# Expert down-projection pipelined one pair earlier, and the first two returned-row loads split by tile

A Trainium2 kernel in raw Bass, reviewed for correctness before it was run.

## The reference

~~~python
import numpy as np
import jax
import jax.numpy as jnp
def _softmax(x, axis=-1):
    return jax.nn.softmax(x, axis=axis)
def _gelu(x):
    return jax.nn.gelu(x, approximate=True)
def _silu(x):
    return jax.nn.silu(x)
def _sigmoid(x):
    return jax.nn.sigmoid(x)
def _layernorm(x, axis=-1, eps=1e-05):
    m = jnp.mean(x, axis=axis, keepdims=True)
    v = jnp.var(x, axis=axis, keepdims=True)
    return (x - m) / jnp.sqrt(v + eps)
def _scatter_add(tgt, idx, src, axis=0):
    return tgt.at[idx].add(src)
def _segment_sum(src, seg, n):
    return jax.ops.segment_sum(src, seg, n)
kernel_name = 'mk_xattn_ffn_d1_seqx_r8_1b0d84'
def setup_inputs(seed: int=0):
    np.random.seed(seed)
    _w = jnp.asarray
    def _rec_inputs():
        import jax
        import jax.numpy as jnp
        _rk = jax.random.key(seed)
        x = -0.0005207 + 1.001 * jax.random.normal(jax.random.fold_in(_rk, 1), (64, 64, 256), jnp.float32)
        _lenS = 64 - jax.random.randint(jax.random.fold_in(_rk, 7), (64,), 0, max(1, 64 // 4) + 1, jnp.int32)
        _lenS2 = 64 - jax.random.randint(jax.random.fold_in(_rk, 8), (64,), 0, max(1, 64 // 4) + 1, jnp.int32)
        _ctx_2048P = jax.random.normal(jax.random.fold_in(_rk, 12), (64, 16, 256), jnp.float32)
        _ctx_2048c = jax.random.dirichlet(jax.random.fold_in(_rk, 512), 0.3 * jnp.ones((16,), jnp.float32), (64, 64))
        _ctx_2048t = jnp.einsum('bsk,bkd->bsd', _ctx_2048c, _ctx_2048P)
        _ctx_2048t = _ctx_2048t * jax.lax.rsqrt(jnp.mean(jnp.square(_ctx_2048t)) + 1e-12) * 0.953939
        ctx_2048 = -5.72187e-05 + 0.999849 * (_ctx_2048t + 0.3 * jax.random.normal(jax.random.fold_in(_rk, 612), (64, 64, 256), jnp.float32))
        _validS = jnp.arange(64)[None, :] < _lenS[:, None]
        _validS2 = jnp.arange(64)[None, :] < _lenS2[:, None]
        _causal = jnp.tril(jnp.ones((64, 64), dtype=bool))
        mask_BxSx4224_bf0 = jnp.logical_not(jnp.ones((64, 64, 528), dtype=bool))
        return (x, ctx_2048, mask_BxSx4224_bf0)
    x, ctx_2048, mask_BxSx4224_bf0 = _rec_inputs()
    def _L0_xattn_setup():
        import jax, jax.numpy as jnp
        import numpy as np
        import math
        DIM = 256
        B, Q_LEN, KV_LEN = (8, 128, 512)
        key = jax.random.key(seed)
        ks = jax.random.split(key, 8)
        x = jax.random.normal(ks[0], (B, Q_LEN, DIM), dtype=jnp.float32)
        mask = jnp.zeros((B, Q_LEN, KV_LEN + Q_LEN), dtype=bool)
        k_cache = jax.random.normal(ks[1], (B, KV_LEN, DIM), dtype=jnp.float32)
        v_cache = jax.random.normal(ks[2], (B, KV_LEN, DIM), dtype=jnp.float32)
        scale = 1.0 / math.sqrt(DIM)
        wq = jax.random.normal(ks[3], (DIM, DIM), dtype=jnp.float32) * scale
        wk = jax.random.normal(ks[4], (DIM, DIM), dtype=jnp.float32) * scale
        wv = jax.random.normal(ks[5], (DIM, DIM), dtype=jnp.float32) * scale
        wo = jax.random.normal(ks[6], (DIM, DIM), dtype=jnp.float32) * scale
        return {'x': x, 'mask': mask, 'k_cache': k_cache, 'v_cache': v_cache, 'wq': wq, 'wk': wk, 'wv': wv, 'wo': wo}
    _L0_xattn_all = _L0_xattn_setup()
    _L0_xattn_in = {k: v for k, v in _L0_xattn_all.items() if k in ('wq', 'wk', 'wv', 'wo')}
    del _L0_xattn_all
    def _L0_ffn_setup():
        import jax, jax.numpy as jnp
        import numpy as np
        B, S, H = (1, 128, 256)
        E, F, FS = (32, 96, 512)
        TOP_K = 4
        SCALE = 0.02
        key = jax.random.key(seed)
        ks = jax.random.split(key, 9)
        return {'hidden_states': jax.random.normal(ks[0], (B, S, H), jnp.float32), 'router_weight': jax.random.normal(ks[1], (E, H), jnp.float32) * SCALE, 'w_gate': jax.random.normal(ks[2], (E, H, F), jnp.float32) * SCALE, 'w_up': jax.random.normal(ks[3], (E, H, F), jnp.float32) * SCALE, 'w_down': jax.random.normal(ks[4], (E, F, H), jnp.float32) * SCALE, 'sw_gate': jax.random.normal(ks[5], (H, FS), jnp.float32) * SCALE, 'sw_up': jax.random.normal(ks[6], (H, FS), jnp.float32) * SCALE, 'sw_down': jax.random.normal(ks[7], (FS, H), jnp.float32) * SCALE, 'sgate_w': jax.random.normal(ks[8], (H, 1), jnp.float32) * SCALE}
    _L0_ffn_all = _L0_ffn_setup()
    _L0_ffn_in = {k: v for k, v in _L0_ffn_all.items() if k in ('router_weight', 'w_gate', 'w_up', 'w_down', 'sw_gate', 'sw_up', 'sw_down', 'sgate_w')}
    del _L0_ffn_all
    return {'x': x, 'ctx_2048': ctx_2048, 'mask_BxSx4224_bf0': mask_BxSx4224_bf0, 'L0_xattn_wq': _L0_xattn_in['wq'], 'L0_xattn_wk': _L0_xattn_in['wk'], 'L0_xattn_wv': _L0_xattn_in['wv'], 'L0_xattn_wo': _L0_xattn_in['wo'], 'L0_ffn_router_weight': _L0_ffn_in['router_weight'], 'L0_ffn_w_gate': _L0_ffn_in['w_gate'], 'L0_ffn_w_up': _L0_ffn_in['w_up'], 'L0_ffn_w_down': _L0_ffn_in['w_down'], 'L0_ffn_sw_gate': _L0_ffn_in['sw_gate'], 'L0_ffn_sw_up': _L0_ffn_in['sw_up'], 'L0_ffn_sw_down': _L0_ffn_in['sw_down'], 'L0_ffn_sgate_w': _L0_ffn_in['sgate_w']}
def reference(x, ctx_2048, mask_BxSx4224_bf0, L0_xattn_wq, L0_xattn_wk, L0_xattn_wv, L0_xattn_wo, L0_ffn_router_weight, L0_ffn_w_gate, L0_ffn_w_up, L0_ffn_w_down, L0_ffn_sw_gate, L0_ffn_sw_up, L0_ffn_sw_down, L0_ffn_sgate_w):
    import jax
    import jax.numpy as jnp
    def _L0_xattn_ref(x, mask, k_cache, v_cache, wq, wk, wv, wo):
        import jax, jax.numpy as jnp
        import numpy as np
        import math
        DIM = 256
        B, Q_LEN, KV_LEN = (8, 128, 512)
        q = jnp.einsum('bsd,ed->bse', x, wq)
        k_new = jnp.einsum('bsd,ed->bse', x, wk)
        v_new = jnp.einsum('bsd,ed->bse', x, wv)
        k = jnp.concatenate([k_cache, k_new], axis=1)
        v = jnp.concatenate([v_cache, v_new], axis=1)
        scale = 1.0 / math.sqrt(q.shape[-1])
        scores = jnp.einsum('bqd,bkd->bqk', q, k) * scale
        attn = jax.nn.softmax(scores, axis=-1)
        out = jnp.einsum('bqk,bkd->bqd', attn, v)
        return jnp.einsum('bqd,ed->bqe', out, wo)
    def _L0_ffn_ref(hidden_states, router_weight, w_gate, w_up, w_down, sw_gate, sw_up, sw_down, sgate_w):
        import jax, jax.numpy as jnp
        import numpy as np
        B, S, H = (1, 128, 256)
        E, F, FS = (32, 96, 512)
        TOP_K = 4
        SCALE = 0.02
        b, s, h = hidden_states.shape
        x = hidden_states.reshape(-1, h)
        T = x.shape[0]
        logits = x @ router_weight.T
        probs = jax.nn.softmax(logits.astype(jnp.float32), axis=-1)
        topv, topi = jax.lax.top_k(probs, TOP_K)
        topv = topv / jnp.sum(topv, axis=-1, keepdims=True)
        topv = topv.astype(probs.dtype)
        combine = jnp.zeros((T, E), probs.dtype).at[jnp.arange(T)[:, None], topi].add(topv)
        g = jnp.einsum('th,ehf->etf', x, w_gate)
        u = jnp.einsum('th,ehf->etf', x, w_up)
        act = jax.nn.silu(g) * u
        out = jnp.einsum('te,etf,efh->th', combine, act, w_down)
        shared = jax.nn.silu(x @ sw_gate) * (x @ sw_up) @ sw_down
        out = out + jax.nn.sigmoid(x @ sgate_w) * shared
        return out.reshape(b, s, h)
    x = x + _L0_xattn_ref(_layernorm(x, axis=-1), mask_BxSx4224_bf0, ctx_2048, ctx_2048, L0_xattn_wq, L0_xattn_wk, L0_xattn_wv, L0_xattn_wo)
    x = x + _L0_ffn_ref(_layernorm(x, axis=-1), L0_ffn_router_weight, L0_ffn_w_gate, L0_ffn_w_up, L0_ffn_w_down, L0_ffn_sw_gate, L0_ffn_sw_up, L0_ffn_sw_down, L0_ffn_sgate_w)
    return x
_drawn_inputs = setup_inputs
def setup_inputs(seed=0):
    import zlib
    import numpy as np
    out = dict(_drawn_inputs(seed))
    spreads = {}
    factors = {'L0_ffn_router_weight': 8.0,
     'L0_ffn_w_gate': 8.0,
     'L0_ffn_w_up': 8.0,
     'L0_ffn_w_down': 8.0,
     'L0_ffn_sw_gate': 4.911,
     'L0_ffn_sw_up': 4.829,
     'L0_ffn_sw_down': 4.861,
     'L0_ffn_sgate_w': 8.0}
    for name, (base, spread) in spreads.items():
        noise = np.random.default_rng([zlib.crc32(name.encode()), seed]).standard_normal(out[name].shape)
        drawn = base * np.exp(spread * noise) if base else spread * noise
        out[name] = jnp.asarray(drawn.astype(out[name].dtype))
    for name, factor in factors.items():
        out[name] = (out[name] * factor).astype(out[name].dtype)
    return out
~~~

## The kernel before

This version passed the check below.

Parts that the change does not touch are left out, as marked.

~~~python
from contextlib import ExitStack
import numpy as np
import concourse.bass as bass
from concourse import mybir
ALU = mybir.AluOpType
ACT = mybir.ActivationFunctionType
AXIS = mybir.AxisListType
F32 = mybir.dt.float32
F32R = mybir.dt.float32r
BF16 = mybir.dt.bfloat16
F16 = mybir.dt.float16
I32 = mybir.dt.int32
U32 = mybir.dt.uint32
P = 128
D = 256
DC = D // P
SEQ = 64
EXPERTS = 32
TOP = 4
F = 96
FS = 512
QUARTER = 32
EPS = 1e-5
SCALE = 1.0 / 16.0
ROW = D + 3 * TOP
RING = 6
BLOCK_SCATTERS = 2 * TOP
def build_xattn_moe(nc, x, ctx_t, wq_t, wk_t, wv, wo_t, router_t, w_gate_up, w_down,
                    sw_gate_up, sw_down, sent, returned, out):
    tokens = x.shape[0]
    tiles = tokens // P
    blocks = tiles // 2
    slot_tiles = (tokens * TOP + QUARTER * EXPERTS) // P
    whole_tiles = (tokens * TOP - (P - QUARTER) * EXPERTS) // P
    mixed_tiles = slot_tiles - whole_tiles
    columns = whole_tiles + 4 * mixed_tiles
    pairs = slot_tiles // 2
    groups = tokens // 512
    GT = 4
    FB = FS // P
    EARLY = 4
    SENT_A_STEP = 8
    SPLIT_FROM = 8
    HEADS = 4
    DOWNS = 4
    YR = 4
    FIRST_MIXED = 3
    LEAD = 2 * FIRST_MIXED
    assert blocks >= RING and pairs % 4 == 0 and tokens * TOP == tiles * P * TOP
    assert whole_tiles == LEAD + 3 * mixed_tiles + 2 and EARLY * 512 >= 4 * 2 * DC * F
    x_v = x.rearrange("(t p) d -> p t d", p=P)
    ctx_t_v = ctx_t.rearrange("(c p) t -> p c t", p=P)
    out_v = out.rearrange("(t p) d -> p t d", p=P)
    sent_head = sent[0:EXPERTS * tokens].rearrange("(e r) w -> r e w", r=tokens)[0:P]
    returned_v = returned[P * slot_tiles:P * slot_tiles + tokens * TOP].rearrange("(t p k) d -> p t k d", p=P, k=TOP)
    with ExitStack() as stack:
        def sb(name, shape, dt=F32):
            return stack.enter_context(nc.sbuf_tensor(name, shape, dt))
        def sem(name):
            return stack.enter_context(nc.semaphore(name))
        def under(*parts):
            with ExitStack() as passing:
                return [passing.enter_context(nc.sbuf_tensor(name, [P, words], dt))
                        for name, words, dt in parts]
        def by_chunk(which, n=0):
            return which[:, n * DC * D:(n + 1) * DC * D].rearrange("p (c e) -> p c e", c=DC)
        def by_tile(which, n=0):
            return which[:, n * 2 * D:(n + 1) * 2 * D].rearrange("p (j d) -> p j d", j=2)
        resid = sb("resid", [P, tiles, D])
        (hnt_rounded,) = under(("hnt_rounded", DC * tokens, F32R))
        hnt = sb("hnt", [P, DC, tokens])
# ... lines 72 to 86 left out
        w_dn = arena[0:F, 0:EXPERTS * D].rearrange("f (e d) -> f e d", e=EXPERTS)
        picked = [arena[:, 2048 * n:2048 * n + 2048].rearrange("p (t k d) -> p t k d", t=2, k=TOP)
                  for n in range(YR)]
        xn, xn_r = by_tile(plain, 0), by_tile(plain_r, 0)
        values = [plain[:, 512 * at:512 * at + 1024].rearrange("p (q d) -> p q d", q=4) for at in (1, 7)]
# ... lines 92 to 178 left out
        psum = [stack.enter_context(nc.psum_tensor(f"bank{i}", [P, 512], F32)) for i in range(8)]
# ... lines 180 to 194 left out
        LAST_ORDER = ((0, 0), (0, 2), (1, 0), (1, 2), (0, 1), (0, 3), (1, 1), (1, 3),
                      *((f, t) for t in range(GT) for f in range(2, FB)))
        drain_gates, drain_ups, drain_sums = (b_k, b_t), (b_v, b_s), (b_o, b_q)
        S = {n: sem(n) for n in (
            "consts", "dve_consts", "no_rows", "shared_w", "expert_w", "down_w",
            "x_stats", "x_moments", "log_ready", "rstd_ready", "xn_ready", "xnt_psum", "xnt_ready", "xnt_lo_ready",
            "w_hi_ready", "w_lo_ready", "wvo_psum", "ctxt_hi_ready", "ctxt_lo_ready", "c_psum", "c_ready",
            "q_psum", "qt_ready", "k_psum", "kt_ready", "v_psum", "v_ready",
            "scores_psum", "negmax_ready", "probs_ready", "probst_psum", "probst_ready",
            "o_psum", "rinv_ready", "attended",
            "h_stats_s", "h_moments_s", "hn_ready", "hnt_psum", "hnt_ready",
            "logits_psum", "logits_ready", "numbered", "named_ready", "breath", "top_val_ready", "top_idx_ready",
            "top_diff_ready", "top_exp_ready", "top_sum_ready", "top_inv_ready", "weights_ready",
            "onehot_ready", "chosen_ready", "taken_ready", "pos_psum", "pos_read", "slot_ready",
            "count_psum", "ends_psum", "table_psum", "route_dve", "route_act", "tables_ready",
            "turned_psum", "gt_ready", "worked_psum", "gate_e_ready", "act_e_ready",
            "act_et_ready", "down_ready",
            "gu_copied", "rounded", "ws_hi_ready", "ws_lo_ready", "hn_hi_ready", "hn_lo_ready", "dn_copied_act", "dn_copied_dve",
            "meant_ready", "meant_both_ready", "back_to_ready", "back_ready",
            "sg_psum", "su_psum", "silu_ready", "shared_act", "shared_psum", "unit_psum", "shared_added",
            "pick_step", "first_gates", "fold_step", "out_done")}
        w_in = [sem(f"{w}_in") for w in ("wq", "wk", "wv", "wo", "router")]
        x_in = [sem(f"x_in{u}") for u in range(2)]
        ctxt_in = [sem(f"ctxt_in{u}") for u in range(2)]
        rows_sent = [sem(f"rows_sent{u}") for u in range(RING)]
        tile_in = [sem(f"tile_in{u}") for u in range(RING)]
        down_sent = [sem(f"down_sent{u}") for u in range(DOWNS)]
        picked_in = [sem(f"picked_in{u}") for u in range(YR)]
        AMID, BEHIND = groups, EARLY
        POOL_CONSTS = 16
        IDENT_MADE = 5
        WARMING = 16
        GATED = 2 * GT
        DVE_CONSTS = 2
        MARK = {"padded": 7, "ends": 11, "from": 30, "gate_den": 32}
        def wait(eng, name, count):
            if count > 0:
                eng.wait_ge(S[name], count)
        def drained(n):
            return range(2 * (n - blocks), 2 * (n - blocks) + 2)
        def hnt_bank(n):
            return b_q if n < blocks else b_y
        def there(b):
            return 0 <= b < blocks
        def tile_of(t):
            return resid[:, t, :]
        def group_of(which, g):
            return which[:, :, GT * P * g:GT * P * g + GT * P]
        def hi_of(g):
            if g == 1:
                return hn_hi_drain
            if g == EARLY + 2:
                return logits_rounded[:, :].rearrange("p (c t) -> p c t", c=DC)
            return group_of(hn_lo_all, EARLY - 1) if g in (EARLY, EARLY + 3) else hn_hi[:, :, :]
        def hi_free(g):
            return {0: 0, 1: 0, 2: FB, EARLY: FB * EARLY, EARLY + 2: 0, EARLY + 3: FB * (EARLY + 1)}.get(g, FB * g if g < EARLY else FB * (g - 1))
        def unit_after(pair):
            return None
        def mixed(pair):
            return (pair - FIRST_MIXED) % 2 == 0 and 0 <= (pair - FIRST_MIXED) // 2 < mixed_tiles
        def mixed_until(pair):
            return min(max((pair - FIRST_MIXED) // 2 + 1, 0), mixed_tiles)
        def column_of(pair):
            return 2 * pair + 3 * mixed_until(pair - 1)
        def turned(pair):
            return pair + 4
        def worked(pair):
            return pair + 5 if pair >= 0 else 0
        def tile_loads(pair):
            return sum(5 if mixed(p) else 2 for p in range(pair % RING, pair + 1, RING))
        def quarter(q):
            return slice(QUARTER * q, QUARTER * q + QUARTER)
        def sums_until(g):
            return g - (1 if g > AMID else 0)
        TURNS = ((0, 0, 0, 2), (1, 1, 1, 2), (1, 1, 1, 2), (1, 1, 1, 1))
        assert len(TURNS) == groups - BEHIND and sum(map(sum, TURNS)) == tiles // 2
        def weighed_by(g, f):
            done = sum(map(sum, TURNS[:max(g - BEHIND, 0)]))
            return done + (sum(TURNS[g - BEHIND][:f + 1]) if g >= BEHIND else 0)
        def load_weight(eng, n):
            w, src = list(zip((*w_att, wr[:, :, :]), (wq_t, wk_t, wv, wo_t, router_t)))[n]
            eng.dma_start(w, src.rearrange("(c p) e -> p c e", p=P)).then_inc(w_in[n], 16)
        block = stack.enter_context(nc.Block())
        @block.sync
        def _(sp):
            def load_x(b):
                u, n = b % 2, b // 2
                if n > 0:
                    sp.wait_ge(x_in[u], 16 * n)
                sp.dma_start(resid[:, 2 * b:2 * b + 2, :], x_v[:, 2 * b:2 * b + 2, :]) \
                    .then_inc(x_in[u], 16)
            def load_ctx_t(b):
# ... lines 287 to 296 left out
            for n in range(-2, blocks):
# ... lines 298 to 314 left out
                if n >= 0:
                    for part, made in enumerate(("q_psum", "k_psum", "v_psum")):
                        wait(sp, made, min(n + 2, blocks))
                        e = 3 * (n - HEADS - 1) + part
                        if 0 <= e < EXPERTS:
                            load_expert(e)
# ... lines 321 to 329 left out
            for u in range(RING):
                sp.wait_ge(rows_sent[u], 16 * BLOCK_SCATTERS * len(range(u, blocks, RING)))
            for pair in range(pairs):
                u = pair % RING
                first, size = column_of(pair), QUARTER if mixed(pair) else P
                _, at = nc.values_load_multi_w_load_instructions(
                    tile_row[0:1, first:first + (5 if mixed(pair) else 2)], engines=[mybir.EngineType.SP],
                    min_val=0, max_val=EXPERTS * tokens - size,
                    skip_runtime_bounds_check_because="a tile's first row is a row of an expert's "
                                                      "region, at most its count less a tile on")
                wait(sp, "turned_psum", pair - RING + 1)
                wait(sp, "back_ready", (pair - RING) // 2 + 1)
                for q in range(P // size):
                    sp.dma_start(loaded[size * q:size * q + size, u, 0, :].bitcast(F32), sent[bass.ds(at[q], size), :]) \
                        .then_inc(tile_in[u], 16)
                sp.dma_start(loaded[:, u, 1, :].bitcast(F32), sent[bass.ds(at[P // size], P), :]).then_inc(tile_in[u], 16)
            sp.wait_ge(S["worked_psum"], worked(pairs - 1))
            for u in range(DOWNS):
                sp.wait_ge(down_sent[u], 32 * (pairs // DOWNS))
            for i in range(tiles // 2):
                wait(sp, "pick_step", i - YR + 1)
                sp.dma_start(picked[i % YR], returned_v[:, 2 * i:2 * i + 2, :, :]) \
                    .then_inc(picked_in[i % YR], 16)
            sp.wait_ge(S["pick_step"], tiles // 2)
            for t in range(tiles - GT, tiles):
                sp.wait_ge(S["shared_added"], t + 1)
                sp.dma_start(out_v[:, t, :], tile_of(t)).then_inc(S["out_done"], 16)
            sp.wait_ge(S["out_done"], 16 * (groups - 1 + GT))
        @block.gpsimd
        def _(pool):
            c = S["consts"]
            pool.memset(ident[:, :], 0.0).then_inc(c, 1)
            pool.memset(before[:, :], 1.0).then_inc(c, 1)
            pool.memset(upto[:, :], 1.0).then_inc(c, 1)
            pool.memset(no_row, 0.0).then_inc(c, 1)
            pool.wait_ge(c, 4)
            pool.affine_select(out=ident[:, :], in_=ident[:, :], compare_op=ALU.not_equal, fill=1.0,
                               base=0, pattern=[[-1, P]], channel_multiplier=1).then_inc(c, 1)
            pool.affine_select(out=before[:, :], in_=before[:, :], compare_op=ALU.is_ge, fill=0.0,
                               base=-1, pattern=[[1, P]], channel_multiplier=-1).then_inc(c, 1)
            pool.affine_select(out=upto[:, :], in_=upto[:, :], compare_op=ALU.is_ge, fill=0.0,
# ... lines 371 to 432 left out
        def _(act):
# ... lines 434 to 447 left out
            def shared_silu(g, f):
                wait(act, "shared_psum", sums_until(g))
                wait(act, "sg_psum", FB * g + f + 1)
                act.activation(act_t[:, f, :], gate_banks[f % 2][:, :], ACT.Silu) \
                    .then_inc(S["silu_ready"], 1)
            def drain_silu(part):
                wait(act, "sg_psum", part + 1)
                act.activation(act_t[:, part % FB, :], drain_gates[part % 2][:, :], ACT.Silu) \
                    .then_inc(S["silu_ready"], 1)
# ... lines 457 to 470 left out
            def inverse_roots(n):
                first, last = (0 if there(n + 2) else 1), (2 if there(n - 2) else 1)
                if first < last:
                    wait(act, "x_moments", min(n + 3, blocks))
                    wait(act, "h_moments_s", n - 1)
                    act.activation(log_var[:, 2 * first:2 * last].rearrange("p (w j) -> p w j", j=2),
                                   both_moments[:, first:last, :, 1], ACT.Ln, bias=eps[:, :]) \
                        .then_inc(S["log_ready"], 1)
                    wait(act, "log_ready", n + 3)
                    wait(act, "xn_ready", min(n + 2, blocks))
                    wait(act, "hn_ready", n - 2)
                    act.activation(rstd[:, 2 * first:2 * last], log_var[:, 2 * first:2 * last], ACT.Exp,
# ... lines 483 to 584 left out
            copied_e = {}
            def experts_to_copy(pair):
                first = column_of(pair)
                more = 7 if mixed(pair + 2) else 0
# ... lines 589 to 594 left out
            def copy_gate_up(pair, first=0, end=4):
                if pair == FIRST_MIXED:
                    act.wait_ge(S["su_psum"], FB * (EARLY - 1))
                    act.wait_ge(S["expert_w"], 16 * EXPERTS)
                wait(act, "worked_psum", pair - 1 if pair > FIRST_MIXED else 0)
                for q in range(first, end):
                    last = act.copy(gu_copy[:, q, :, :],
# ... lines 602 to 605 left out
            for g in range(2, EARLY):
                for f in range(FB):
                    shared_silu(g, f)
                    if g == EARLY - 1 and f == 0:
                        act.wait_ge(S["tables_ready"], 9)
                        experts_to_copy(FIRST_MIXED)
                    if g == EARLY - 1 and f in (1, 2):
                        copy_gate_up(FIRST_MIXED, 2 * f - 2, 2 * f)
                split_hn_hi(g + 1)
            split_hn_hi(EARLY + 1)
# ... lines 616 to 621 left out
            def expert_silu(pair):
                wait(act, "turned_psum", turned(pair - 2) if pair > 1 else 0)
                wait(act, "worked_psum", pair + 1)
                act.activation(act_e[pair % 2], gu_views[pair % 2][:, :, 0:F], ACT.Silu) \
                    .then_inc(S["gate_e_ready"], 1)
            def copy_down(pair):
                if pair == FIRST_MIXED:
                    act.wait_ge(S["down_w"], 16)
                wait(act, "worked_psum", worked(pair - 2) if pair > FIRST_MIXED else 0)
                for q in (2, 3):
                    last = act.copy(dn_copy[:, q, :], w_dn[:, bass.ds(copied_e[pair][q], 1), :]
                                    .rearrange("f e d -> f (e d)"))
                last.then_inc(S["dn_copied_act"], 1)
            act.wait_ge(S["tables_ready"], 9)
            expert_gt(0)
            expert_gt(1)
            for pair in range(pairs):
                expert_silu(pair)
                if mixed(pair + 2) and pair + 2 > FIRST_MIXED:
                    copy_gate_up(pair + 2)
                if pair + 2 < pairs:
                    expert_gt(pair + 2)
                if mixed(pair + 3) and pair > 0 and (pair + 3 - FIRST_MIXED) % 4 == 0:
                    experts_to_copy(pair + 3)
                if mixed(pair - 2):
                    copy_down(pair - 2)
                k = unit_after(pair - 1)
                if k is not None and k < 2 * FB and k % 2 == 0:
                    wait(act, "sg_psum", FB * AMID + k // 2 + 1)
                    act.activation(act_t[:, k // 2, :], b_s[:, :], ACT.Silu).then_inc(S["silu_ready"], 1)
            def store(g):
                act.wait_ge(S["pick_step"], GT // 2 * (g + 1))
                act.wait_ge(S["shared_added"], GT * (g + 1))
                act.dma_start(out_v[:, GT * g:GT * (g + 1), :], resid[:, GT * g:GT * (g + 1), :]) \
                    .then_inc(S["out_done"], 16)
            stored = 0
            for g in range(BEHIND, groups):
                for f in range(FB):
                    shared_silu(g, f)
                    if g == BEHIND and f == FB - 1:
                        split_hn_hi(EARLY + 3)
                    if f == FB - 2:
                        while stored < min(g, weighed_by(g - 1, FB - 1) // 2):
                            store(stored)
                            stored += 1
# ... lines 667 to 670 left out
        def _(pe):
# ... lines 672 to 678 left out
            def three_products(out_view, column, stationary, moving, late_sem=None, count=0):
                terms = [(0, 0), (0, 1), (1, 0)] if column else [(0, 0), (1, 0), (0, 1)]
                for n, (s_part, m_part) in enumerate(terms):
                    if n == 2 and late_sem is not None:
                        wait(pe, late_sem, count)
# ... lines 684 to 687 left out
            def shared_products(g, f, bank, first_column, done):
# ... lines 689 to 694 left out
                last = three_products(bank[:, :], False,
                                      lambda part, c: (ws_hi, ws_lo)[part][:, c, at:at + P],
                                      lambda part, c: (hi_of(g), group_of(hn_lo_all, g))[part][:, c, :],
                                      "hn_lo_ready" if first else None, g + 1)
                last.then_inc(S[done], 1)
            def shared_gate(g, f):
# ... lines 701 to 708 left out
            def last_down(g):
                wait(pe, "shared_added", GT * g)
                for f, t in LAST_ORDER:
                    wait(pe, "shared_act", FB * g + (FB - 1 if t % 2 and f < FB - 1 else f + 1))
                    last = pe.matmul(last_banks[t][:, 0:256], act_t[:, f, P * t:P * t + P], ws_d[:, f, :],
                                     start=(f == 0), stop=(f == FB - 1))
# ... lines 715 to 754 left out
            for n in range(-1, blocks + 4):
# ... lines 756 to 771 left out
                if 0 <= n - blocks < FB:
# ... lines 773 to 777 left out
                    for part in drained(n):
                        wait(pe, "silu_ready", part - 1)
                        shared_products(part // FB, part % FB, drain_gates[part % 2], 0, "sg_psum")
                if there(n):
# ... lines 782 to 801 left out
                if there(n - 3):
                    b = n - 3
                    wait(pe, "hn_ready", b + 1)
                    wait(pe, "qt_ready", min(n + 1, blocks))
                    if n >= blocks:
                        wait(pe, "c_ready", blocks)
# ... lines 808 to 814 left out
                if 0 <= n - blocks < FB:
                    wait(pe, "v_ready", blocks)
                    wait(pe, "probs_ready", blocks)
                    for part in drained(n):
                        wait(pe, "shared_act", part - 1)
                        shared_products(part // FB, part % FB, drain_ups[part % 2], FS, "su_psum")
                if there(n + 1):
# ... lines 822 to 897 left out
            def token_tables():
# ... lines 899 to 901 left out
                pe.matmul(new_view, ones_e[:, :], tile_new, start=True, stop=True) \
                    .then_inc(S["table_psum"], 1)
            def expert_transpose(pair, signalled=False):
                u = pair % RING
                pe.wait_ge(tile_in[u], 16 * tile_loads(pair))
# ... lines 907 to 933 left out
            def experts_of(pair):
# ... lines 935 to 940 left out
                return values
            def expert_up(pair, e, signalled=False):
                wait(pe, "gt_ready", pair + 1)
                wait(pe, "act_e_ready", pair - 1)
                view, rows_t = gu_views[pair % 2], gt[pair % 2]
                for s in (1, 0):
                    if s == 0 and mixed(pair):
                        wait(pe, "gu_copied", mixed_until(pair))
                    for c in range(DC):
# ... lines 950 to 954 left out
                        else:
                            last = pe.matmul(view[:, s, :], rows_t[:, s, c, :],
                                             w_gu[:, c, bass.ds(e[s - 2 + len(e)], 1), :]
                                             .rearrange("p e f -> p (e f)"),
                                             start=(c == 0), stop=(c == DC - 1))
                if signalled:
                    last.then_inc(S["worked_psum"], 1)
            def expert_act_transpose(pair):
# ... lines 963 to 967 left out
                last.then_inc(S["turned_psum"], 1)
            def expert_down(pair, e):
                wait(pe, "down_ready", pair - 1)
                wait(pe, "act_et_ready", pair + 1)
                bank, act = down_banks[pair % 2], act_et[pair % 3]
                if mixed(pair):
                    wait(pe, "dn_copied_act", mixed_until(pair))
                    wait(pe, "dn_copied_dve", mixed_until(pair))
                for s in range(2):
                    if s == 0 and mixed(pair):
                        for q in range(4):
                            pe.matmul(bank[quarter(q), 0:D], act[:, 0, quarter(q)], dn_copy[:, q, :],
                                      start=True, stop=True, tile_position=(0, QUARTER * q))
                    else:
                        last = pe.matmul(bank[:, D * s:D * s + D], act[:, s, :],
                                         w_dn[:, bass.ds(e[s - 2 + len(e)], 1), :].rearrange("p e d -> p (e d)"),
                                         start=True, stop=True)
                last.then_inc(S["worked_psum"], 1)
            def shared_unit(k):
# ... lines 987 to 994 left out
                elif k % 2 == 0:
                    wait(pe, "shared_psum", g)
                    wait(pe, "silu_ready", FB * g + f)
                    wait(pe, "shared_act", FB * g + f)
                    shared_products(g, f, b_s, 0, "sg_psum")
                else:
                    wait(pe, "silu_ready", FB * g + f + 1)
                    shared_products(g, f, b_s, FS, "su_psum")
            e = [experts_of(0), experts_of(1)]
            expert_up(0, e[0], signalled=True)
            for pair in range(pairs):
                ahead = pair + 2 < pairs
                if ahead:
                    e.append(experts_of(pair + 2))
                    expert_transpose(pair + 2, signalled=pair == 0)
                if pair == 0:
                    pe.wait_ge(S["shared_added"], GT * EARLY)
                if pair > 0:
                    expert_act_transpose(pair - 1)
                if pair + 1 < pairs:
                    expert_up(pair + 1, e[pair + 1], signalled=pair <= 2)
                if pair > 2:
                    expert_down(pair - 3, e[pair - 3])
                if unit_after(pair) is not None:
                    shared_unit(unit_after(pair))
            expert_act_transpose(pairs - 1)
            expert_down(pairs - 3, e[pairs - 3])
            pe.wait_ge(S["shared_added"], GT * BEHIND)
            shared_gate(BEHIND, 0)
            expert_down(pairs - 2, e[pairs - 2])
            wait(pe, "act_et_ready", pairs)
            shared_gate(BEHIND, 1)
            expert_down(pairs - 1, e[pairs - 1])
            shared_up(BEHIND, 0)
            pe.wait_ge(S["down_ready"], pairs - 1)
            shared_up(BEHIND, 1)
            pe.wait_ge(S["down_ready"], pairs)
            for g in range(BEHIND, groups):
                for f in range(2 if g == BEHIND else 0, FB):
                    shared_gate_up(g, f)
                if g < groups - 1:
                    shared_down(g)
                else:
                    last_down(g)
        @block.vector
        def _(dve):
# ... lines 1041 to 1067 left out
            def split_ws_lo(n):
                wait(dve, "ws_hi_ready", n + 1)
                piece = slice(FS * (n % 2), FS * (n % 2) + FS)
                dve.tensor_tensor(ws_lo[:, n // 2, piece], ws_gu[:, n // 2, piece],
                                  ws_hi[:, n // 2, piece].bitcast(F32), ALU.subtract).then_inc(S["ws_lo_ready"], 1)
# ... lines 1073 to 1077 left out
            def shared_mul(g, f):
                wait(dve, "silu_ready", FB * g + f + 1)
                wait(dve, "su_psum", FB * g + f + 1)
                dve.tensor_tensor(act_t[:, f, :], up_banks[f % 2][:, :], act_t[:, f, :], ALU.mult) \
                    .then_inc(S["shared_act"], 1)
            def drain_mul(part):
                wait(dve, "silu_ready", part + 1)
                wait(dve, "su_psum", part + 1)
                place = act_t[:, part % FB, :]
                dve.tensor_tensor(place, drain_ups[part % 2][:, :], place, ALU.mult) \
# ... lines 1088 to 1109 left out
            def weights_sum(b):
                wait(dve, "top_exp_ready", b + 1)
                wait(dve, "weights_ready", b)
                dve.tensor_reduce(top_sum[:, b % 2, :], top_exp[:, b % 2, :, :], AXIS.X,
                                  ALU.add).then_inc(S["top_sum_ready"], 1)
            def weights_inverse(b):
                wait(dve, "top_sum_ready", b + 1)
# ... lines 1117 to 1123 left out
            for n in range(-2, blocks + 5):
# ... lines 1125 to 1160 left out
                if there(n - 5):
                    b = n - 5
                    whole = [P, 2, TOP, EXPERTS]
                    wait(dve, "slot_ready", b)
                    wait(dve, "logits_ready", min(b + 2, blocks))
                    wait(dve, "pos_psum", b + 1)
                    dve.tensor_tensor(slot_prod[:, :, :, :], onehot[:, :, :, :],
# ... lines 1168 to 1196 left out
                if there(n - 5):
                    b = n - 5
                    wait(dve, "pos_read", b + 1)
                    with nc.allow_low_precision(reason="one whole number and zeros"):
                        dve.tensor_reduce(slot[:, 2 * b:2 * b + 2, :], slot_prod[:, :, :, :], AXIS.X,
                                          ALU.add).then_inc(S["slot_ready"], 1)
                if there(n - 5):
                    weights(n - 5)
# ... lines 1205 to 1234 left out
                if there(n - 4):
                    b = n - 4
                    wait(dve, "onehot_ready", b + 1)
                    with nc.allow_low_precision(reason="sums of 0 and 1, exact in float16"):
                        dve.tensor_reduce(chosen[b % 2][:, :, :],
                                          onehot[:, :, :, :].rearrange("p t k e -> p t e k"),
                                          AXIS.X, ALU.add).then_inc(S["chosen_ready"], 1)
                if there(n - 1):
                    wait(dve, "probs_ready", n)
# ... lines 1244 to 1246 left out
                if there(n - 4):
# ... lines 1248 to 1250 left out
                    dve.tensor_tensor(taken[b % 2][:, 1, :], taken[b % 2][:, 0, :],
                                      chosen[b % 2][:, 0, :], ALU.add).then_inc(S["taken_ready"], 1)
                    wait(dve, "taken_ready", 2 * b + 1)
                    dve.tensor_tensor(taken[(b + 1) % 2][:, 0, :], taken[b % 2][:, 1, :],
                                      chosen[b % 2][:, 1, :], ALU.add).then_inc(S["taken_ready"], 1)
                if 0 <= n - SPLIT_FROM - 1 < 2 * DC:
                    split_ws_lo(n - SPLIT_FROM - 1)
# ... lines 1258 to 1401 left out
            def expert_act_copy(pair):
                wait(dve, "worked_psum", worked(pair - 3))
                wait(dve, "turned_psum", turned(pair))
                dve.tensor_copy(act_et[pair % 3].rearrange("p s q -> p (s q)"),
                                act_banks[pair % 2][0:F, 0:2 * P]) \
                    .then_inc(S["act_et_ready"], 1)
            def expert_down_copy(pair):
                u = pair % DOWNS
                if pair >= DOWNS:
# ... lines 1411 to 1417 left out
            def back_of(half, step):
# ... lines 1419 to 1436 left out
                if step == 2:
                    wait(dve, "meant_both_ready", half + 1)
                    dve.tensor_reduce(back_to[:, half % 4, :, :], meant_both[:, :, :, :], AXIS.X, ALU.add) \
                        .then_inc(S["back_to_ready"], 1)
                if step == 3:
# ... lines 1442 to 1445 left out
            def unit_add(t):
                wait(dve, "unit_psum", t + 1)
                tile = tile_of(GT * AMID + t)
                dve.scalar_tensor_tensor(tile, b_s[:, 0:256], shared_gate[:, GT * AMID + t:GT * AMID + t + 1],
                                         tile, ALU.mult, ALU.add).then_inc(S["shared_added"], 1)
            copied_e = {}
            def experts_to_copy(pair):
                first = column_of(pair)
                more = 7 if mixed(pair + 2) else 0
                _, values = nc.values_load_multi_w_load_instructions(
                    tile_expert[0:1, first:first + 2 + more], engines=[mybir.EngineType.DVE],
                    min_val=0, max_val=EXPERTS - 1,
                    skip_runtime_bounds_check_because="a tile's first row over the rows of a region "
                                                      "is the number of an expert")
                copied_e[pair], copied_e[pair + 2] = values[0:2], values[7:9]
            def copy_down(pair):
                if pair == FIRST_MIXED:
                    dve.wait_ge(S["down_w"], 16)
                wait(dve, "worked_psum", worked(pair - 2) if pair > FIRST_MIXED else 0)
                for q in (0, 1):
                    last = dve.tensor_copy(dn_copy[:, q, :], w_dn[:, bass.ds(copied_e[pair][q], 1), :]
                                           .rearrange("f e d -> f (e d)"))
                last.then_inc(S["dn_copied_dve"], 1)
            for pair in range(pairs):
                expert_act(pair)
                if pair % 2 == 0:
                    back_of(pair // 2, 0)
                if pair > 3:
                    expert_down_copy(pair - 4)
                if pair % 2 == 0:
                    back_of(pair // 2, 1)
                if pair > 0:
                    expert_act_copy(pair - 1)
                if pair % 2 == 0:
                    back_of(pair // 2, 2)
                    back_of(pair // 2, 3)
                if mixed(pair - 2):
                    if (pair - 2 - FIRST_MIXED) % 4 == 0:
                        experts_to_copy(pair - 2)
                    copy_down(pair - 2)
                k = unit_after(pair - 1)
                if k is not None and k < 2 * FB and k % 2 == 1:
                    f = k // 2
                    wait(dve, "silu_ready", FB * AMID + f + 1)
                    wait(dve, "su_psum", FB * AMID + f + 1)
                    dve.tensor_tensor(act_t[:, f, :], b_s[:, :], act_t[:, f, :], ALU.mult) \
                        .then_inc(S["shared_act"], 1)
                if k is not None and k >= 2 * FB:
                    unit_add(k - 2 * FB)
            expert_down_copy(pairs - 4)
            expert_act_copy(pairs - 1)
            expert_down_copy(pairs - 3)
            expert_down_copy(pairs - 2)
            expert_down_copy(pairs - 1)
            def fold(i, g):
                wait(dve, "shared_added", GT * g)
                dve.wait_ge(picked_in[i % YR], 16 * (i // YR + 1))
                rows_t = picked[i % YR]
                dve.tensor_tensor(rows_t[:, :, 0:2, :], rows_t[:, :, 0:2, :], rows_t[:, :, 2:4, :], ALU.add) \
                    .then_inc(S["fold_step"], 1)
                wait(dve, "fold_step", 2 * i + 1)
                dve.tensor_tensor(rows_t[:, :, 0, :], rows_t[:, :, 0, :], rows_t[:, :, 1, :], ALU.add) \
                    .then_inc(S["fold_step"], 1)
                wait(dve, "fold_step", 2 * i + 2)
                both = resid[:, 2 * i:2 * i + 2, :]
                dve.tensor_tensor(both, both, rows_t[:, :, 0, :], ALU.add).then_inc(S["pick_step"], 1)
            weighed = 0
            for g in range(BEHIND, groups):
                for f in range(FB):
                    shared_mul(g, f)
                    while weighed < weighed_by(g, f):
                        fold(weighed, g)
                        weighed += 1
                wait(dve, "pick_step", weighed)
                shared_add(g)
                if g == BEHIND:
                    split_hn_lo(EARLY + 3)
_OUT = ((64, 64, 256), "float32")
def kernel(x, ctx_2048, mask_BxSx4224_bf0, L0_xattn_wq, L0_xattn_wk, L0_xattn_wv, L0_xattn_wo,
           L0_ffn_router_weight, L0_ffn_w_gate, L0_ffn_w_up, L0_ffn_w_down, L0_ffn_sw_gate,
           L0_ffn_sw_up, L0_ffn_sw_down, L0_ffn_sgate_w):
    import concourse.bacc as bacc
    from concourse.bass_utils import run_bass_kernel_spmd
    def laid(a):
# ... lines 1530 to 1551 left out
    args = {name: nc.dram_tensor(name, a.shape, mybir.dt.from_np(a.dtype), kind="ExternalInput").ap()
            for name, a in arrays.items()}
    tokens = xs.shape[0]
    sent = nc.dram_tensor("sent", (EXPERTS * tokens + P, ROW), F32, kind="Internal").ap()
    returned = nc.dram_tensor("returned", (2 * tokens * TOP + EXPERTS * P, width), F32, kind="Internal").ap()
    out = nc.dram_tensor("out", (tokens, width), F32, kind="ExternalOutput").ap()
# ... lines 1558 to 1561 left out
~~~

## The change

The expert loop ran each pair's down product three trips behind its start. The change runs it two trips behind, and moves the PSUM evacuation and the mixed-pair weight copies forward with it. One signalled `expert_up` is dropped and `worked()` is re-based to match. In the tail, the first `HALVED` = 2 loads of returned rows are each split into two one-tile DMAs, so the fold on VectorE can start on the first tile while the second is still arriving.

~~~diff
--- before.py
+++ after.py
@@ -44,8 +44,9 @@
     HEADS = 4
     DOWNS = 4
     YR = 4
     FIRST_MIXED = 3
+    HALVED = 2
     LEAD = 2 * FIRST_MIXED
     assert blocks >= RING and pairs % 4 == 0 and tokens * TOP == tiles * P * TOP
     assert whole_tiles == LEAD + 3 * mixed_tiles + 2 and EARLY * 512 >= 4 * 2 * DC * F
     x_v = x.rearrange("(t p) d -> p t d", p=P)
@@ -213,8 +214,9 @@
             "meant_ready", "meant_both_ready", "back_to_ready", "back_ready",
             "sg_psum", "su_psum", "silu_ready", "shared_act", "shared_psum", "unit_psum", "shared_added",
             "pick_step", "first_gates", "fold_step", "out_done")}
         w_in = [sem(f"{w}_in") for w in ("wq", "wk", "wv", "wo", "router")]
+        half_in = [sem(f"half_in{i}") for i in range(HALVED)]
         x_in = [sem(f"x_in{u}") for u in range(2)]
         ctxt_in = [sem(f"ctxt_in{u}") for u in range(2)]
         rows_sent = [sem(f"rows_sent{u}") for u in range(RING)]
         tile_in = [sem(f"tile_in{u}") for u in range(RING)]
@@ -258,9 +260,9 @@
             return 2 * pair + 3 * mixed_until(pair - 1)
         def turned(pair):
             return pair + 4
         def worked(pair):
-            return pair + 5 if pair >= 0 else 0
+            return pair + 4 if pair >= 0 else 0
         def tile_loads(pair):
             return sum(5 if mixed(p) else 2 for p in range(pair % RING, pair + 1, RING))
         def quarter(q):
             return slice(QUARTER * q, QUARTER * q + QUARTER)
@@ -347,10 +349,15 @@
             for u in range(DOWNS):
                 sp.wait_ge(down_sent[u], 32 * (pairs // DOWNS))
             for i in range(tiles // 2):
                 wait(sp, "pick_step", i - YR + 1)
-                sp.dma_start(picked[i % YR], returned_v[:, 2 * i:2 * i + 2, :, :]) \
-                    .then_inc(picked_in[i % YR], 16)
+                if i < HALVED:
+                    for j in range(2):
+                        sp.dma_start(picked[i % YR][:, j, :, :], returned_v[:, 2 * i + j, :, :]) \
+                            .then_inc((half_in[i], picked_in[i % YR])[j], 16)
+                else:
+                    sp.dma_start(picked[i % YR], returned_v[:, 2 * i:2 * i + 2, :, :]) \
+                        .then_inc(picked_in[i % YR], 16)
             sp.wait_ge(S["pick_step"], tiles // 2)
             for t in range(tiles - GT, tiles):
                 sp.wait_ge(S["shared_added"], t + 1)
                 sp.dma_start(out_v[:, t, :], tile_of(t)).then_inc(S["out_done"], 16)
@@ -642,10 +649,10 @@
                 if pair + 2 < pairs:
                     expert_gt(pair + 2)
                 if mixed(pair + 3) and pair > 0 and (pair + 3 - FIRST_MIXED) % 4 == 0:
                     experts_to_copy(pair + 3)
-                if mixed(pair - 2):
-                    copy_down(pair - 2)
+                if mixed(pair - 1):
+                    copy_down(pair - 1)
                 k = unit_after(pair - 1)
                 if k is not None and k < 2 * FB and k % 2 == 0:
                     wait(act, "sg_psum", FB * AMID + k // 2 + 1)
                     act.activation(act_t[:, k // 2, :], b_s[:, :], ACT.Silu).then_inc(S["silu_ready"], 1)
@@ -1011,15 +1018,14 @@
                     pe.wait_ge(S["shared_added"], GT * EARLY)
                 if pair > 0:
                     expert_act_transpose(pair - 1)
                 if pair + 1 < pairs:
-                    expert_up(pair + 1, e[pair + 1], signalled=pair <= 2)
-                if pair > 2:
-                    expert_down(pair - 3, e[pair - 3])
+                    expert_up(pair + 1, e[pair + 1], signalled=pair <= 1)
+                if pair > 1:
+                    expert_down(pair - 2, e[pair - 2])
                 if unit_after(pair) is not None:
                     shared_unit(unit_after(pair))
             expert_act_transpose(pairs - 1)
-            expert_down(pairs - 3, e[pairs - 3])
             pe.wait_ge(S["shared_added"], GT * BEHIND)
             shared_gate(BEHIND, 0)
             expert_down(pairs - 2, e[pairs - 2])
             wait(pe, "act_et_ready", pairs)
@@ -1469,21 +1475,21 @@
             for pair in range(pairs):
                 expert_act(pair)
                 if pair % 2 == 0:
                     back_of(pair // 2, 0)
-                if pair > 3:
-                    expert_down_copy(pair - 4)
+                if pair > 2:
+                    expert_down_copy(pair - 3)
                 if pair % 2 == 0:
                     back_of(pair // 2, 1)
                 if pair > 0:
                     expert_act_copy(pair - 1)
                 if pair % 2 == 0:
                     back_of(pair // 2, 2)
                     back_of(pair // 2, 3)
-                if mixed(pair - 2):
-                    if (pair - 2 - FIRST_MIXED) % 4 == 0:
-                        experts_to_copy(pair - 2)
-                    copy_down(pair - 2)
+                if mixed(pair - 1):
+                    if (pair - 1 - FIRST_MIXED) % 4 == 0:
+                        experts_to_copy(pair - 1)
+                    copy_down(pair - 1)
                 k = unit_after(pair - 1)
                 if k is not None and k < 2 * FB and k % 2 == 1:
                     f = k // 2
                     wait(dve, "silu_ready", FB * AMID + f + 1)
@@ -1491,25 +1497,32 @@
                     dve.tensor_tensor(act_t[:, f, :], b_s[:, :], act_t[:, f, :], ALU.mult) \
                         .then_inc(S["shared_act"], 1)
                 if k is not None and k >= 2 * FB:
                     unit_add(k - 2 * FB)
-            expert_down_copy(pairs - 4)
+            expert_down_copy(pairs - 3)
             expert_act_copy(pairs - 1)
-            expert_down_copy(pairs - 3)
             expert_down_copy(pairs - 2)
             expert_down_copy(pairs - 1)
             def fold(i, g):
                 wait(dve, "shared_added", GT * g)
-                dve.wait_ge(picked_in[i % YR], 16 * (i // YR + 1))
-                rows_t = picked[i % YR]
-                dve.tensor_tensor(rows_t[:, :, 0:2, :], rows_t[:, :, 0:2, :], rows_t[:, :, 2:4, :], ALU.add) \
-                    .then_inc(S["fold_step"], 1)
-                wait(dve, "fold_step", 2 * i + 1)
-                dve.tensor_tensor(rows_t[:, :, 0, :], rows_t[:, :, 0, :], rows_t[:, :, 1, :], ALU.add) \
-                    .then_inc(S["fold_step"], 1)
-                wait(dve, "fold_step", 2 * i + 2)
-                both = resid[:, 2 * i:2 * i + 2, :]
-                dve.tensor_tensor(both, both, rows_t[:, :, 0, :], ALU.add).then_inc(S["pick_step"], 1)
+                u = i % YR
+                parts = [slice(0, 1), slice(1, 2)] if i < HALVED else [slice(0, 2)]
+                for n, part in enumerate(parts):
+                    if part.stop == 1:
+                        dve.wait_ge(half_in[i], 16)
+                    else:
+                        dve.wait_ge(picked_in[u], 16 * (i // YR + 1))
+                    rows_t = picked[u][:, part]
+                    steps = 2 * (i + min(i, HALVED) + n)
+                    dve.tensor_tensor(rows_t[:, :, 0:2, :], rows_t[:, :, 0:2, :], rows_t[:, :, 2:4, :], ALU.add) \
+                        .then_inc(S["fold_step"], 1)
+                    wait(dve, "fold_step", steps + 1)
+                    dve.tensor_tensor(rows_t[:, :, 0, :], rows_t[:, :, 0, :], rows_t[:, :, 1, :], ALU.add) \
+                        .then_inc(S["fold_step"], 1)
+                    wait(dve, "fold_step", steps + 2)
+                    both = resid[:, 2 * i + part.start:2 * i + part.stop, :]
+                    last = dve.tensor_tensor(both, both, rows_t[:, :, 0, :], ALU.add)
+                last.then_inc(S["pick_step"], 1)
             weighed = 0
             for g in range(BEHIND, groups):
                 for f in range(FB):
                     shared_mul(g, f)
~~~

## The check

The check is the build for the chip, then a run in the instruction-level simulator with its race detector on. The run must end, and the outputs must be finite and agree with the reference within bounds. The ways it can end:

A. it passes
B. a data race: two accesses to the same memory (SBUF, PSUM or DRAM) that nothing orders, a PSUM bank conflict among them
C. a semaphore race: a wait that different increments can meet, or an increment or clear that is not ordered with a wait and can change what the wait sees
D. deadlock or hang: instructions wait on each other for ever, whether the build finds the cycle, the simulator stops, or the run times out
E. NaN or inf turns up in an output or on the way
F. wrong values: finite, but they differ from the reference by more than the check allows
G. a read of memory that was never written or still holds another tile's data, or an access out of bounds
H. the build refuses the kernel: no space, an operand or instruction that the hardware rules do not allow, or a check of the builder such as low-precision accumulation
I. the chip stops the program with an error

## The review, before the run

Sizes: 4096 tokens, `tiles` = 32, `blocks` = 16, `slot_tiles` = 136, `pairs` = 68. The mixed pairs are 3, 5, …, 65.

**`worked_psum` counts (highest risk).**
- Signalled ups are `expert_up(0)` before the loop, then up(1) and up(2) from `signalled=pair <= 1`. That gives counts 1 to 3.
- Trip 2 runs up(3) unsignalled, then down(0), which gives 4. So down(p) lands at p+4, which is `worked(p)`.
- `expert_silu(p)` waits for p+1. For p ≥ 3 that is down(p-3), issued just after up(p) in the same PE trip, so it covers up(p).
- `copy_gate_up` waits for pair-1, which covers up(pair-2), the previous reader of `gu_copy`.
- The total is 3 + 68 = 71 = `worked(67)`, the value SP waits for before `picked` overwrites `w_dn`.

**Deadlock.** In PE trip n, down(n-2) needs the following, all produced before or in trip n-1 of the other engines:
- `act_et_ready` n-1, from `expert_act_copy(n-2)` in VectorE trip n-1.
- `down_ready` n-3, from the copy of pair n-4, also in VectorE trip n-1.
- For a mixed pair, both `dn_copied_*`, from `copy_down(n-2)` in trip n-1 of ScalarE and VectorE.

`copy_down(p)` in trip p+1 waits for `worked(p-2)`, issued in PE trip p. VectorE trip n copies down(n-3), issued in PE trip n-1. No cycle is found.

**Buffers used again.**
- `act_et[pair % 3]` is guarded by `worked(pair - 3)`.
- `down_banks[pair % 2]` is guarded by `down_ready` pair-1.
- `dn_copy` is guarded by `worked(pair - 2)`, the previous mixed pair.
- The four down-result slots still see copies of p and p-4 four trips apart, with the `down_sent` ring unchanged.
- `copied_e` entries are loaded before use. On VectorE the load uses the same shifted condition as the copy. On ScalarE, `copied_e[3]` and `copied_e[5]` are loaded before the loop.

**Tail of the expert loop.** Trips 2 to 67 issue down(0) to down(65), and 66 and 67 follow. VectorE copies 0 to 64 in the loop, then 65, 66, 67. Copy 65 now precedes `expert_act_copy(67)`, which is harmless: down(65) is issued in PE trip 67 and of `act_et_ready` needs only 66. Before `shared_gate(BEHIND, 0)` PE has made the same waits as before, so the reuse of banks by the shared products keeps its ordering.

**Split loads.** `half_in[0]` and `half_in[1]` each receive one increment of 16. `picked_in[u]` still gains 16 per use of the slot, so `16 * (i // YR + 1)` holds. No semaphore is shared by two transfers in flight. SP reuses slot 0 at i = 4 only after `pick_step` ≥ 1.

**Fold counts.** `steps` runs 0, 2 for i = 0; 4, 6 for i = 1; 8 for i = 2; 10 for i = 3. That matches two `fold_step` increments per part. `pick_step` rises once per i, on the last part. The first half's add into `resid` carries no increment, but VectorE runs in order and the later increment covers it. `copy_down` already relies on this by signalling only its last copy.

**Shapes.** `picked[u][:, part]` keeps a size-1 tile axis, so later indexing stays four-dimensional. `sent[0:EXPERTS * tokens]` already indexes an AP partially. The sums and their order per element are unchanged.

**Early start.** Down(0) now runs in PE trip 2. The `shared_added` wait in trip 0 already frees the banks from the early shared work. VectorE reads `tile_expert` in trip 4, after `gate_e_ready`, which follows ScalarE's `tables_ready` wait.

**Least trusted place.** PE's own wait on `down_w` before down(0) lies in omitted lines. It had to precede old trip 3 and must now precede trip 2. PE's wait on `expert_w` is also omitted and must come before `expert_up(0)`, so the two very likely stand together before the loop. About 127 semaphores fit in the 256 on the core, of which some are reserved.

A 90%, B 4%, C 1%, D 2%, E 0.5%, F 1%, G 0.5%, H 1%, I 0%

Forecast: A.

## The result

The version passed the check. It also gave the right result on a Trainium2 chip.

## An earlier try

An earlier version of this change failed with a semaphore race:

~~~text
SemaphoreRace: DVE (I-16113) waits for semaphore $219 picked_in0 >= 16, which can be met by SP (I-2059) (incremented it to 16) and also by SP (I-2060) (incremented it to 32): on hardware the wait may pass after either.
~~~

From that version to this one:

~~~diff
--- before.py
+++ after.py
@@ -209,18 +209,19 @@
             "onehot_ready", "chosen_ready", "taken_ready", "pos_psum", "pos_read", "slot_ready",
             "count_psum", "ends_psum", "table_psum", "route_dve", "route_act", "tables_ready",
             "turned_psum", "gt_ready", "worked_psum", "gate_e_ready", "act_e_ready",
             "act_et_ready", "down_ready",
             "gu_copied", "rounded", "ws_hi_ready", "ws_lo_ready", "hn_hi_ready", "hn_lo_ready", "dn_copied_act", "dn_copied_dve",
             "meant_ready", "meant_both_ready", "back_to_ready", "back_ready",
             "sg_psum", "su_psum", "silu_ready", "shared_act", "shared_psum", "unit_psum", "shared_added",
             "pick_step", "first_gates", "fold_step", "out_done")}
         w_in = [sem(f"{w}_in") for w in ("wq", "wk", "wv", "wo", "router")]
+        half_in = [sem(f"half_in{i}") for i in range(HALVED)]
         x_in = [sem(f"x_in{u}") for u in range(2)]
         ctxt_in = [sem(f"ctxt_in{u}") for u in range(2)]
         rows_sent = [sem(f"rows_sent{u}") for u in range(RING)]
         tile_in = [sem(f"tile_in{u}") for u in range(RING)]
         down_sent = [sem(f"down_sent{u}") for u in range(DOWNS)]
         picked_in = [sem(f"picked_in{u}") for u in range(YR)]
         AMID, BEHIND = groups, EARLY
         POOL_CONSTS = 16
         IDENT_MADE = 5
@@ -346,19 +347,19 @@
                 sp.dma_start(loaded[:, u, 1, :].bitcast(F32), sent[bass.ds(at[P // size], P), :]).then_inc(tile_in[u], 16)
             sp.wait_ge(S["worked_psum"], worked(pairs - 1))
             for u in range(DOWNS):
                 sp.wait_ge(down_sent[u], 32 * (pairs // DOWNS))
             for i in range(tiles // 2):
                 wait(sp, "pick_step", i - YR + 1)
                 if i < HALVED:
                     for j in range(2):
                         sp.dma_start(picked[i % YR][:, j, :, :], returned_v[:, 2 * i + j, :, :]) \
-                            .then_inc(picked_in[i % YR], 16)
+                            .then_inc((half_in[i], picked_in[i % YR])[j], 16)
                 else:
                     sp.dma_start(picked[i % YR], returned_v[:, 2 * i:2 * i + 2, :, :]) \
                         .then_inc(picked_in[i % YR], 16)
             sp.wait_ge(S["pick_step"], tiles // 2)
             for t in range(tiles - GT, tiles):
                 sp.wait_ge(S["shared_added"], t + 1)
                 sp.dma_start(out_v[:, t, :], tile_of(t)).then_inc(S["out_done"], 16)
             sp.wait_ge(S["out_done"], 16 * (groups - 1 + GT))
         @block.gpsimd
@@ -1495,26 +1496,27 @@
                     wait(dve, "su_psum", FB * AMID + f + 1)
                     dve.tensor_tensor(act_t[:, f, :], b_s[:, :], act_t[:, f, :], ALU.mult) \
                         .then_inc(S["shared_act"], 1)
                 if k is not None and k >= 2 * FB:
                     unit_add(k - 2 * FB)
             expert_down_copy(pairs - 3)
             expert_act_copy(pairs - 1)
             expert_down_copy(pairs - 2)
             expert_down_copy(pairs - 1)
-            def picks(i, n):
-                return i // YR + 1 + (n if i < HALVED else 1 if i % YR < HALVED else 0)
             def fold(i, g):
                 wait(dve, "shared_added", GT * g)
                 u = i % YR
                 parts = [slice(0, 1), slice(1, 2)] if i < HALVED else [slice(0, 2)]
                 for n, part in enumerate(parts):
-                    dve.wait_ge(picked_in[u], 16 * picks(i, n))
+                    if part.stop == 1:
+                        dve.wait_ge(half_in[i], 16)
+                    else:
+                        dve.wait_ge(picked_in[u], 16 * (i // YR + 1))
                     rows_t = picked[u][:, part]
                     steps = 2 * (i + min(i, HALVED) + n)
                     dve.tensor_tensor(rows_t[:, :, 0:2, :], rows_t[:, :, 0:2, :], rows_t[:, :, 2:4, :], ALU.add) \
                         .then_inc(S["fold_step"], 1)
                     wait(dve, "fold_step", steps + 1)
                     dve.tensor_tensor(rows_t[:, :, 0, :], rows_t[:, :, 0, :], rows_t[:, :, 1, :], ALU.add) \
                         .then_inc(S["fold_step"], 1)
                     wait(dve, "fold_step", steps + 2)
                     both = resid[:, 2 * i + part.start:2 * i + part.stop, :]
~~~

## Which parts matter

Each of these was run through the same check:

- the change without its part at lines 351 to 647 (from `sp.dma_start(picked[i % YR], returned_v[:, 2 * i:2 * i + 2, :, :]) \`) of the kernel before: deadlocked ("DeadlockException: Deadlock detected! / simulate(): machine quiescent with 46 timeline(s) still parked — deadlock: /   core 0 I-12805: parked on DeviceAcquire { device: Engine { engine: PE, component: WAIT_STAGE }, role: OTHER, parts: DeviceParts { mask: 65535, mode: 0 } }")
- the change without its part at lines 1495 to 1511 (from `expert_down_copy(pairs - 4)`) of the kernel before: failed with a data race ("RaceCondition: Single-core race (core 0) / WRITE(arena2) without proper synchronization with prior op WRITE(arena2) which is DVE instruction #1077, but this WRITE is only synchronized with DVE instructions through #1072. / Prior Instruction I-16076 : DVE TensorScalarPtr wait:S[back_to_ready]>=33 out=[dt.float32@arena2_set+1024:[[4096, 128], [1, 256]]] in=[dt.float32@bank2_set:[[512, 128], [1, 256]], dt.float32@back_to_set:[[32, 128], [1, 1]]] op0=AluOpType.mult reverse0=False op1=AluOpType.bypass reverse1=False apply_transpose=False is_tensor_scalar_addr")

## Why

The result decides: the version passed, and it also gave the right result on a Trainium2 chip. The earlier try and the two runs with a part left out show which places carry the weight.

**Two half loads, two semaphores.** For i below `HALVED` = 2, SP starts two DMAs into one slot. Their increments are chosen by `.then_inc((half_in[i], picked_in[i % YR])[j], 16)`, and the fold waits for `half_in[i]`, then for `picked_in[u]`. The earlier try put both on `picked_in`. The tool reported that a wait for `picked_in0 >= 16` "can be met by SP (I-2059)" and also by "SP (I-2060)", so the count did not say which tile had landed. The Trainium skill's page "DMA: Bandwidth & Descriptors" has the same rule: two transfers in flight that share a semaphore can fill each other's count. Because `picked_in[u]` still gains 16 per use of the slot, the old `16 * (i // YR + 1)` needs no correction.

**Load and fold belong together.** The run without lines 351 to 647 put back the whole-pair load, and also the late `copy_down` on ScalarE. It deadlocked.
- In code order, SP issues loads 0 to 3 and then stands before load 4 at `wait(sp, "pick_step", i - YR + 1)`, which asks for 1.
- VectorE comes to `fold(0, BEHIND)` after the fourth `shared_mul`, because `TURNS[0]` is (0, 0, 0, 2). It stops at `dve.wait_ge(half_in[i], 16)`.
- In that variant nothing increments `half_in`, and the first `pick_step` increment stands behind this wait. VectorE waits for an increment that no engine makes, and SP waits for VectorE.

The late ScalarE copy closes no cycle in the printed lines: `copy_down(n - 2)` in trip n needs only products of earlier PE trips, plus the transposes at the head of PE trip n through `expert_gt`, whose body is omitted. The two parts were not run apart, and the parked PE instruction cannot be tied to a line.

**Tail of the down copies.** The loop now copies pair - 3, so trip 67 copies pair 64 and the tail must start at `expert_down_copy(pairs - 3)`, pair 65. The run without lines 1495 to 1511 kept the shifted loop and put back the old tail, which begins with pair 64 again, and the old `fold` as well. It failed with an unordered write over a VectorE write in `arena2`, a tensor that the printed lines of `fold` do not name. The prior write waits for `back_to_ready` >= 33, which fits half 32 (pairs 64 and 65) if the omitted wait is `pair // 2 + 1`. The second writer is not printed, so a repeated copy of pair 64 is a reading that fits.

**`worked_psum`.** Ups 0, 1 and 2 signal. Trip 2 runs up(3) unsignalled and then down(0), which makes 4 = `worked(0)`. The 68 downs bring the total to 71 = `worked(67)`. Keeping `pair + 5` would make SP wait for 72, which never comes. Keeping `signalled=pair <= 2` would let up(3) meet the count meant for down(0). Neither was run.

**Mixed copies.** Down(n - 2) in PE trip n needs both `copy_down(n - 2)`, which now stand in trip n - 1 of ScalarE and VectorE. Before `dn_copy` is overwritten, `worked(pair - 2)` covers the previous mixed pair.

**Fold counts.** `steps` is 0, 2, 4, 6, 8, 10 and so on, two increments per part. Without the term `min(i, HALVED)`, later waits would already be met when reached (not run).

**Not settled.** PE's wait for `down_w` is in omitted lines. The pass fits an order there, but the line cannot be quoted. No run isolates the one-trip shift from the split loads.

## On a chip

The chip run gave the right result, so nothing shown is left open about the values of that run. A pass in the simulator alone would not show the time gained, and no timing is shown. That the half loads do not depend on which transfer lands first rests on the code's separate semaphores and on the skill page for DMA.

## The review in hindsight

The forecast was right. Two steps decided it. One was the full count of `worked_psum`, 3 ups plus 68 downs, with down(p) landing at p + 4. The other, said of the split loads, was "No semaphore is shared by two transfers in flight", which is exactly where the earlier try failed. The review also saw that the tail order changed and that down copies 0 to 64 lie in the loop, the fact the second left-out run seems to turn on.

One argument is right but leaves a step out: the first half's add into `resid` is called safe because "VectorE runs in order and the later increment covers it". That covers the store of these tiles, which waits for `pick_step`. It does not speak of the two adds against each other: if the unprinted writer in the second left-out run is the repeated copy of pair 64, the detector does report two VectorE writes to the same bytes when no wait stands between them. The two adds cannot meet in this way because the halves write different tiles, starting at `2 * i + part.start`. The disjoint tiles were in the printed slice and should have been named.

## What to carry to other kernels

When one load is split in two so that work can start on the first half, give each half its own semaphore: a shared count does not tell which half landed. Change the loads and the waits together, since a wait whose increment was left out never ends. When a pipeline stage moves by a trip, recount which items the loop now handles and trim the tail to match; the run with the old tail left in place failed with a write-over-write race.
